# A change to a kernel

A Trainium2 kernel in Tile. Each change is traced through the code before it is run; then its result is given, and at the end why.

## The inputs

From the reference program:

~~~python
kernel_name = 'mk_prb_d2_jaxref_r8_4bf721'
~~~

The reference program's inputs, by name, type and shape:

~~~text
L0_attn_x: float32 [2, 1024, 512]
L0_attn_Wqkv: float32 [512, 384]
L0_attn_bqkv: float32 [384]
L0_attn_Wo: float32 [128, 512]
L0_attn_bo: float32 [512]
L0_ffn_W_res: float32 [16, 512]
L0_ffn_W_pre: float32 [4, 512]
L0_ffn_W_post: float32 [4, 512]
L0_ffn_H_res_base: float32 [4, 4]
L0_ffn_H_pre_base: float32 [4]
L0_ffn_H_post_base: float32 [4]
L0_ffn_gate: float32 [1]
L0_ffn_W_branch: float32 [128, 128]
L1_attn_Wq: float32 [4096, 512]
L1_attn_Wk_down: float32 [256, 512]
L1_attn_Wv_down: float32 [256, 512]
L1_attn_Wk_up: float32 [1024, 256]
L1_attn_Wv_up: float32 [1024, 256]
L1_attn_Wo: float32 [512, 4096]
L1_ffn_weight: float32 [512, 512]
L1_ffn_lora_A: float32 [8, 512, 16]
L1_ffn_lora_B: float32 [8, 16, 512]
L1_ffn_gw1: float32 [32, 512]
L1_ffn_gb1: float32 [32]
L1_ffn_ln_gamma: float32 [32]
L1_ffn_ln_beta: float32 [32]
L1_ffn_gw2: float32 [8, 32]
L1_ffn_gb2: float32 [8]
~~~

## The kernel

This version passes the check below. Parts that the changes do not touch are left out, as marked.

~~~python
import itertools
import math
from contextlib import ExitStack
import concourse.bass as bass
import concourse.tile as tile
from concourse import mybir
from concourse._compat import with_exitstack
F16 = mybir.dt.float16
F32 = mybir.dt.float32
AF = mybir.ActivationFunctionType
ALU = mybir.AluOpType
AX = mybir.AxisListType
PSUM = bass.MemoryType.PSUM
P = 128
S = 1024
NB = 2
NT = S // P
H = 512
NC = H // P
NH = 32
NG = 8
NEG = -1e+30
CAPACITY = 768.0
LN_EPS = 1e-5
RMS_EPS = 1.1920929e-07
FB, HB, PB, LB, XB, WB = 4, 3, 3, 3, 4, 5
QR = 32
NR = P // QR
LG = ((0, 1, 2, 3), (4, 5, 6, 7))
MP = (1, 3, 6, 7)
NP = (1, 3, 5, 7)
LP = ((0, 1, 2, 4, 5, 6, 7), (0,))
F0 = (((0, 1, 2, 3), (4, 5, 6, 7)), (range(0, 8),))
FP = ((0, 2, 0, 2, 0, 2, 0, 2), (1, 1, 1, 1, 1, 1, 1, 1))
X1 = 4
SH = 4
SK0, SKN, MX0, MXN, LN1 = 1, 116, 122, 74, 198
G0, G1, GL, WT, LX, LA = 16, 200, 3, 220, 231, 240
AVD, WOD = 5, 10
KVN, QN, QNN, QH = 19, 18, 24, 1
FW, FF = 212, 221
BS, BP, BV = 4, 3, 1
CQ, CV = (0, 1), (1, 0)
PSCALE = 16384.0
@with_exitstack
def tile_model(ctx: ExitStack, tc: tile.TileContext, out: bass.AP, a: dict):
    nc = tc.nc
    V, A, G = nc.vector, nc.scalar, nc.gpsimd
    const = ctx.enter_context(tc.tile_pool(name="const", bufs=1))
    sb = ctx.enter_context(tc.tile_pool(name="sb", bufs=2))
    ps = ctx.enter_context(tc.tile_pool(name="ps", bufs=2, space=PSUM))
    count = [0]
    def T(tag, shape, dt=F32, bufs=None):
        count[0] += 1
        kw = {} if bufs is None else {"bufs": bufs}
        return sb.tile(shape, dt, tag=tag, name=f"{tag}_{count[0]}", **kw)
    def C(name, shape, dt=F32):
        return const.tile(shape, dt, tag=name, name=name)
    def PP(shape=(P, 512)):
        count[0] += 1
        return ps.tile(list(shape), F32, tag="pp", name=f"pp_{count[0]}", bufs=BP)
    def bc(ap, axis, n):
        return ap.unsqueeze(axis).to_broadcast(
            [*ap.shape[:axis], n, *ap.shape[axis:]])
    PASSES = ((0, 0), (0, 1), (1, 0))
    def mm3(dst, pairs):
        n = len(pairs)
        for i, (lhs, rhs) in enumerate(pairs):
            for j, (l, r) in enumerate(PASSES):
                nc.tensor.matmul(dst, lhs(l), rhs(r),
                                 start=(i == 0 and j == 0),
                                 stop=(i == n - 1 and j == 2))
    def split_pool(stage, hl_hi, hl_lo, scale):
        G.tensor_scalar(stage, stage, scale, 1.0, ALU.mult, ALU.mult)
        G.tensor_scalar(hl_hi, stage, 1.0, 1.0, ALU.mult, ALU.mult)
        G.tensor_tensor(hl_lo, stage, hl_hi, ALU.subtract)
    def split_dve(src, hl_hi, hl_lo, scale):
        V.tensor_scalar(hl_hi, src, scale, None, ALU.mult)
        V.scalar_tensor_tensor(hl_lo, src, scale, hl_hi, ALU.mult, ALU.subtract)
    def evac(src, hl_hi, hl_lo, scale):
        A.activation(hl_hi, src, AF.Copy, scale=scale)
        return V.scalar_tensor_tensor(hl_lo, src, scale, hl_hi, ALU.mult, ALU.subtract)
# ... lines 83 to 93 left out
    acc = {}
    def load_x(b):
        for t in range(NT):
            acc[b, t] = C(f"acc{b}_{t}", [P, H])
            nc.sync.dma_start(acc[b, t], a["x"][(b * NT + t) * P:(b * NT + t + 1) * P, :])
# ... lines 99 to 101 left out
    def part0(*shape):
        n = math.prod(shape)
        v = w0[:, cut[0]:cut[0] + n]
        cut[0] += n
        return v
# ... lines 107 to 128 left out
    gs = C("gs", [P, 2])
    def split_w0a():
        evac(st_v[:, :, 128:152], wv0[:, :, 0, 128:152], wv0[:, :, 1, 128:152], 256.0)
        evac(st_v[:, :, 0:128], wv0[:, :, 0, 0:128], wv0[:, :, 1, 0:128], 8.0)
    def split_w0b():
        evac(st_qk, wqk0[:, :, 0, :], wqk0[:, :, 1, :], 8.0)
        A.activation(bqkv, bqkv, AF.Copy, scale=32.0)
        split_pool(st_o[:, 0:P], wb0[:, 0], wb0[:, 1], 32.0)
        split_pool(st_o[:, P:], wo0[:, 0], wo0[:, 1], 32.0)
        split_pool(bo_st, bo[:, 0], bo[:, 1], 32.0)
        A.activation(gs[:, 1:2], gate, AF.Exp, scale=-1.0)
        V.tensor_scalar(gs[:, 0:1], gs[:, 1:2], 1.0, 4.0, ALU.add, ALU.mult)
        V.reciprocal(gs[:, 0:1], gs[:, 0:1])
        V.tensor_tensor(gs[:, 1:2], gs[:, 1:2], gs[:, 0:1], ALU.mult)
    last_pool, last_row, last_T = [None], [None], [None]
    last_hi, last_lo, last_hm = [None], [None], [None]
    def after(*insts):
        st = ExitStack()
        for i in insts:
            st.enter_context(tc.issue_after(i.ins))
        return st
    def rsqrt(y, ve, tag):
        t = T(tag, list(ve.shape), bufs=2)
        A.activation(t, ve, AF.Ln)
        A.activation(y, t, AF.Exp, scale=-0.5)
        V.tensor_tensor(t, y, y, ALU.mult)
        V.tensor_tensor(t, t, ve, ALU.mult)
        V.tensor_scalar(t, t, -0.5, 1.5, ALU.mult, ALU.add)
        V.tensor_tensor(y, y, t, ALU.mult)
    def layernorm(b, tag):
        mv = C(f"mv{tag}{b}", [P, NT, 2])
        rs = C(f"rs{tag}{b}", [P, 3, NT])
        return mv, rs
    def layernorm_tiles(b, mv, rs, ts):
        ve = T("ve", [P, NT], bufs=2)
        sl = slice(ts[0], ts[-1] + 1)
        for t in ts:
            st = T("bnst", [P, 6], bufs=2)
            V.bn_stats(st, acc[b, t])
            V.bn_aggr(mv[:, t, :], st)
        V.tensor_scalar(ve[:, sl], mv[:, sl, 1], LN_EPS, None, ALU.add)
        rsqrt(rs[:, 0, sl], ve[:, sl], "rs")
        V.tensor_scalar(rs[:, 2, sl], rs[:, 0, sl], 4.0, None, ALU.mult)
        V.scalar_tensor_tensor(rs[:, 1, sl], mv[:, sl, 0], -1.0, rs[:, 2, sl],
                               ALU.mult, ALU.mult)
    def normed_T(b, mv, rs, t, dst, pool, tags=(("f2k", FB), ("h2k", HB))):
        xn = T(tags[0][0], [P, NC, P], bufs=tags[0][1])
        xf = xn.rearrange("p c d -> p (c d)")
        hl = T(tags[1][0], [P, NC, 2, P], F16, bufs=tags[1][1])
        if pool == 2:
            A.activation(xf, acc[b, t], AF.Identity, scale=rs[:, 2, t:t + 1], bias=rs[:, 1, t:t + 1])
        elif pool:
            G.tensor_scalar(xf, acc[b, t], rs[:, 2, t:t + 1], rs[:, 1, t:t + 1], ALU.mult, ALU.add)
        else:
            V.tensor_scalar(xf, acc[b, t], rs[:, 2, t:t + 1], rs[:, 1, t:t + 1], ALU.mult, ALU.add)
        last_hi[0] = A.activation(hl[:, :, 0, :], xn, AF.Copy)
        eng = G if pool else V
        lo = eng.tensor_tensor(hl[:, :, 1, :], xn, hl[:, :, 0, :], ALU.subtract)
        (last_pool if pool else last_lo)[0] = lo
        last_T[0] = nc.sync.dma_start_transpose(dst, hl.rearrange("p c l d -> p (c l d)"))
    def proj_T(w, xT, half):
        p = PP()
        sl = slice(4 * half, 4 * half + 4)
        mm3(p, [(lambda l, c=c: w(c, l), lambda r, c=c: xT[:, sl, 2 * c + r, :])
                for c in range(NC)])
        return p
    def rows_scores(q, K, W):
        pieces = [(0, W)] if W <= 512 else [(0, W // 2), (W // 2, W // 2)]
        got = []
        for o, w in pieces:
            count[0] += 1
            pt = ps.tile([P, 512], F32, tag="s", name=f"s_{count[0]}", bufs=BS)
            mm3(pt[:, :w], [(q, lambda r: K[:, r, o:o + w])])
            got.append((o, w, pt))
        return got
    def rows_exp(pieces, causal, scale):
        W = pieces[-1][0] + pieces[-1][1]
        Pm = T("P", [P, S], bufs=PB)
        nm = T("nm", [P, 2], bufs=4)
        last = None
        for k, (o, w, pt) in enumerate(pieces):
            first = 1.0e30 if last is None else last
            if causal and o + w == W:
                last_row[0] = V.tensor_tensor_reduce(Pm[:, o:o + w], pt[:, :w], mask[:, 512 - w:],
                                       -scale, first, ALU.add, ALU.min,
                                       nm[:, k:k + 1])
            else:
                last_row[0] = V.tensor_scalar(Pm[:, o:o + w], pt[:, :w], -scale, first,
                                ALU.mult, ALU.min, accum_out=nm[:, k:k + 1])
            last = nm[:, k:k + 1]
# ... lines 219 to 222 left out
    def rows_pad(W):
        n = -(-W // P)
        hl = T("Phl", [P, 2 * S], F16, bufs=LB)[:, :2 * n * P].rearrange("p (l k) -> p l k", l=2)
        if W < n * P:
            G.memset(hl[:, :, W:], 0.0)
        return hl
    def rows_hi(Pm, r, W, pool, hl):
        V.reciprocal(r[:, 1:2], r[:, 0:1])
        A.activation(r[:, 1:2], r[:, 1:2], AF.Copy, scale=PSCALE)
        if pool:
            A.activation(Pm[:, :W], Pm[:, :W], AF.Copy, scale=r[:, 1:2])
            A.activation(hl[:, 0, :W], Pm[:, :W], AF.Copy)
        else:
            A.activation(hl[:, 0, :W], Pm[:, :W], AF.Copy, scale=r[:, 1:2])
    def rows_lo(Pm, r, W, pool, hl, dst):
        if pool:
            G.tensor_tensor(hl[:, 1, :W], Pm[:, :W], hl[:, 0, :W], ALU.subtract)
        else:
            V.scalar_tensor_tensor(hl[:, 1, :W], Pm[:, :W], r[:, 1:2], hl[:, 0, :W],
                                   ALU.mult, ALU.subtract)
        nc.sync.dma_start_transpose(dst, hl.rearrange("p l k -> p (l k)"))
    pending = []
    def row_step(q=None, K=None, W=None, causal=None, scale=None, dst=None, pool=None):
        if q is not None:
            pieces = rows_scores(q, K, W)
        old = None
        if pending:
            old = pending.pop()
            rows_hi(*old[:5])
        if q is not None:
            pending.append((*rows_exp(pieces, causal, scale), pool, rows_pad(W), dst))
        if old:
            rows_lo(*old)
    def out_tile():
        count[0] += 1
        return ps.tile([P, 512], F32, tag="av", name=f"av_{count[0]}", bufs=BV)
    def attn_out(p, Vh, PT, nj):
        for j in range(nj):
            for k, (l, r) in enumerate(PASSES):
                nc.tensor.matmul(p, Vh(j, l), PT(r * nj + j),
                                 start=(j == 0 and k == 0),
                                 stop=(j == nj - 1 and k == 2))
    SC0 = 1.0 / (math.sqrt(128.0) * 1024.0)
    logit, Hm, sk = {}, {}, {}
    def front0(b):
        mv, rs = layernorm(b, "a")
        xT = T("xT", [P, NT, 2 * NC, P], F16, bufs=1)
        for ts in F0[b]:
            layernorm_tiles(b, mv, rs, ts)
            for t in ts:
                if b == 0:
                    tags = ("wq", 4), (("h2k", HB), ("wo", WB))[t % 2]
                    normed_T(b, mv, rs, t, xT[:, t], FP[b][t], tags)
                    if t == X1:
                        with tc.issue_after(last_T[0].ins):
                            load_x(1)
                else:
                    normed_T(b, mv, rs, t, xT[:, t], FP[b][t])
            if b == 0 and ts[0] == 0:
                split_w0a()
        lead = [x[0] for x in (last_pool, last_hi, last_lo)]
        ms = T("rms", [P, NT], bufs=2)
        V.tensor_tensor(ms, rs[:, 0], rs[:, 0], ALU.mult)
        V.tensor_tensor(ms, ms, mv[:, :, 1], ALU.mult)
        V.tensor_scalar(ms, ms, RMS_EPS, None, ALU.add)
        rf = T("rf", [P, NT], bufs=2)
        rsqrt(rf, ms, "rs")
        V.tensor_scalar(rf, rf, 1.0 / 1024.0, None, ALU.mult)
        lg = C(f"lg{b}", [P, NT, 24])
        Vh = T("V", [P, NT, 2, P], F16, bufs=2)
        for t in range(NT):
            p = PP()
            mm3(p[:, :152], [(lambda l, c=c: xT[:, t, 2 * c + l, :],
                              lambda r, c=c: wv0[:, c, r, :]) for c in range(NC)])
            V.scalar_tensor_tensor(lg[:, t, :], p[:, 128:152], rf[:, t:t + 1], base24,
                                   ALU.mult, ALU.add)
            if CV[b]:
                vf = T("y", [P, P], bufs=1)
                A.activation(vf, p[:, 0:128], AF.Copy)
                A.activation(Vh[:, t, 0, :], vf, AF.Copy)
                G.tensor_tensor(Vh[:, t, 1, :], vf, Vh[:, t, 0, :], ALU.subtract)
            else:
                evac(p[:, 0:128], Vh[:, t, 0, :], Vh[:, t, 1, :], 1.0)
        logit[b] = lg
        hh = C(f"hh{b}", [P, NT, 2, 4])
        l4 = lg[:, :, 16:24].rearrange("p t (k n) -> p t k n", k=2)
        mx = T("hmx", [P, NT, 2], bufs=1)
        V.tensor_reduce(mx, l4, AX.X, ALU.max)
        V.tensor_tensor(hh, l4, bc(mx, 3, 4), ALU.subtract)
        A.activation(hh, hh, AF.Exp)
        V.tensor_reduce(mx, hh, AX.X, ALU.add)
        V.reciprocal(mx, mx)
        V.tensor_tensor(hh, hh, bc(mx, 3, 4), ALU.mult)
        V.tensor_scalar(hh[:, :, 1, :], hh[:, :, 1, :], 1.0 / 128.0, None, ALU.mult)
        if b == 0:
            with after(*lead):
                split_w0b()
        Q = T("Q", [P, 2, S], F16, bufs=2)
        K = T("K", [P, 2, S], F16, bufs=2)
        for half in range(2):
            sl = slice(512 * half, 512 * half + 512)
            for k, dst in ((0, Q), (1, K)):
                p = proj_T(lambda c, l: wqk0[:, c, l, k * P:(k + 1) * P], xT, half)
                if CQ[b]:
                    qf = T("f2k", [P, 512], bufs=FB)
                    A.activation(qf, p, AF.Identity, bias=bqkv[:, k:k + 1])
                    A.activation(dst[:, 0, sl], qf, AF.Copy)
                    G.tensor_tensor(dst[:, 1, sl], qf, dst[:, 0, sl], ALU.subtract)
                    continue
                A.activation(dst[:, 0, sl], p, AF.Identity, bias=bqkv[:, k:k + 1])
                V.scalar_tensor_tensor(dst[:, 1, sl], p, bqkv[:, k:k + 1],
                                       dst[:, 0, sl], ALU.add, ALU.subtract)
        return Q, K, Vh, xT, hh, rs
    def branch0(b, xT, hh):
        y4s = []
        for t in range(NT):
            p = PP((P, 4, P))
            for n in range(4):
                mm3(p[:, n], [(lambda l: xT[:, t, 2 * n + l, :], lambda r: wb0[:, r, :])])
            y4 = T("wq", [P, 4, P], bufs=4)
            for n in range(4):
                A.activation(y4[:, n], p[:, n], AF.Copy, scale=hh[:, t, 0, n:n + 1])
            G.tensor_tensor(y4[:, 0:2], y4[:, 0:2], y4[:, 2:4], ALU.add)
            y = T("ysum", [P, P], bufs=8)
            G.tensor_tensor(y, y4[:, 0], y4[:, 1], ALU.add)
            y4s.append(y)
        return y4s
    def branch0_add(b, t, y4, hh):
        y = y4
        y4 = T("f2k", [P, 4, P], bufs=FB)
        G.tensor_tensor(y4, bc(y, 1, 4), bc(hh[:, t, 1, :], 2, P), ALU.mult)
        af = acc[b, t]
        G.tensor_tensor(af, af, y4.rearrange("p i c -> p (i c)"), ALU.add)
    def attn0_rows(b, half, Q, K):
        PTs = []
        for i in range(4 * half, 4 * half + 4):
            if i % 2 == 0:
                PTs.append(T("PT", [P, 2 * NT, 2, P], F16, bufs=3))
            row_step(lambda l: Q[:, l, i * P:(i + 1) * P], K, S, False, SC0, PTs[-1][:, :, i % 2],
                     i in LP[b])
        row_step()
        return PTs
    def attn0_out(b, half, Vh, PTs):
        p = out_tile()
        for k in range(2):
            attn_out(p[:, 256 * k:256 * k + 256], lambda j, l: Vh[:, j, l, :],
                     lambda n: PTs[k][:, n].rearrange("p a b -> p (a b)"), NT)
        ao = T("f2k", [P, 512], bufs=FB)
        bv = bqkv[:, 2:3]
        A.activation(ao, p, AF.Identity, bias=bv, scale=1.0 / PSCALE)
        hl = T("wo", [P, 2, 512], F16, bufs=WB)
        A.activation(hl[:, 0], ao, AF.Copy)
        G.tensor_tensor(hl[:, 1], ao, hl[:, 0], ALU.subtract)
        for q in range(4):
            t = 4 * half + q
            p = PP()
            for r in range(2):
                nc.tensor.matmul(p, row, bo[:, r], start=(r == 0), stop=False)
            for k, (l, r) in enumerate(PASSES):
                nc.tensor.matmul(p, hl[:, l, q * P:(q + 1) * P], wo0[:, r, :],
                                 start=False, stop=(k == 2))
            V.scalar_tensor_tensor(acc[b, t], p, 1.0 / 1024.0, acc[b, t], ALU.mult, ALU.add)
    def sinkhorn(b, lg, lo=0, hi=NT):
        ts = slice(lo, hi)
        if (b, 0) not in sk:
            for k, n in enumerate((16, 16, 16, 4, 4, 8)):
                sk[b, k] = T(f"sk{k}", [P, NT, n], bufs=1)
            Hm[b] = C(f"Hm{b}", [P, NT, 4, 4])
        Z, Kt, M = [sk[b, k][:, ts].rearrange("p t (i j) -> p t i j", j=4) for k in range(3)]
        aa, bb = sk[b, 3][:, ts], sk[b, 4][:, ts]
        h2 = sk[b, 5][:, ts].rearrange("p t (i j) -> p t i j", j=2)
        Hb = Hm[b][:, ts]
        f2 = lambda x: x.rearrange("p t i j -> p (t i) j")
        f1 = lambda x: x.rearrange("p t i -> p (t i)")
        cols = lambda x: x.rearrange("p t i j -> p t j i")
        def over_i(x):
            return bc(x, 2, 4)
        def over_j(x):
            return bc(f1(x), 2, 4)
        V.tensor_scalar(Z.rearrange("p t i j -> p t (i j)"), lg[:, ts, 0:16], 10.0, None, ALU.mult)
        yield
        V.tensor_reduce(aa, Z, AX.X, ALU.max)
        V.tensor_tensor(f2(Z), f2(Z), over_j(aa), ALU.subtract)
        A.activation(M, Z, AF.Exp)
        V.tensor_reduce(aa, M, AX.X, ALU.add)
        A.activation(aa, aa, AF.Ln)
        V.tensor_tensor(f2(Z), f2(Z), over_j(aa), ALU.subtract)
        V.tensor_reduce(bb, cols(Z), AX.X, ALU.max)
        V.tensor_tensor(Z, Z, over_i(bb), ALU.subtract)
        A.activation(M, Z, AF.Exp)
        V.tensor_reduce(bb, cols(M), AX.X, ALU.add)
        A.activation(bb, bb, AF.Ln)
        V.tensor_tensor(Z, Z, over_i(bb), ALU.subtract)
        A.activation(Kt, Z, AF.Exp)
        yield
        def sums(d, x, rows):
            if b == 0:
                V.tensor_reduce(d, x if rows else cols(x), AX.X, ALU.add)
            elif rows:
                G.tensor_tensor(h2, x[:, :, :, 0:2], x[:, :, :, 2:4], ALU.add)
                G.tensor_tensor(d, h2[:, :, :, 0], h2[:, :, :, 1], ALU.add)
            else:
                h3 = h2.rearrange("p t i j -> p t (i j)").rearrange("p t (k j) -> p t k j", k=2)
                G.tensor_tensor(h3, x[:, :, 0:2, :], x[:, :, 2:4, :], ALU.add)
                G.tensor_tensor(d, h3[:, :, 0, :], h3[:, :, 1, :], ALU.add)
            V.reciprocal(d, d)
        E = V if b == 0 else G
        x = Kt
        for it in range(1, 50):
            if x is not Kt:
                E.tensor_tensor(M, Kt, over_i(bb), ALU.mult)
            sums(aa, x, True)
            x = M
            if b == 0:
                yield
            E.tensor_tensor(f2(M), f2(Kt), over_j(aa), ALU.mult)
            sums(bb, M, False)
            if it == 25:
                A.activation(aa, aa, AF.Ln)
                A.activation(bb, bb, AF.Ln)
                V.tensor_tensor(f2(Z), f2(Z), over_j(aa), ALU.add)
                V.tensor_tensor(Z, Z, over_i(bb), ALU.add)
                A.activation(Kt, Z, AF.Exp)
                x = Kt
            yield
        V.tensor_tensor(M, M, over_i(bb), ALU.mult)
        V.tensor_scalar(Hb, M, gs[:, 0:1], None, ALU.mult)
        for n in range(4):
            last_hm[0] = V.tensor_scalar(Hb[:, :, n, n], Hb[:, :, n, n], gs[:, 1:2], None, ALU.add)
    def mix0_units(b, t, rs, pool):
        got = {}
        def load():
            xr = got["xr"] = T("xr", [P, H], bufs=XB)
            with after(t0):
                nc.sync.dma_start(xr, a["x"][(b * NT + t) * P:(b * NT + t + 1) * P, :])
            with tc.issue_after(p0.ins):
                G.tensor_scalar(xr, xr, rs[:, 2, t:t + 1], rs[:, 1, t:t + 1], ALU.mult, ALU.add)
        def stream(j):
            xj = got["xr"][:, j * P:(j + 1) * P]
            if pool:
                m = T("f2k", [P, H], bufs=FB)
                for i in range(NC):
                    A.activation(m[:, i * P:(i + 1) * P], xj, AF.Copy, scale=Hm[b][:, t, i, j:j + 1])
                G.tensor_tensor(acc[b, t], acc[b, t], m, ALU.add)
                return
            for i in range(NC):
                d = acc[b, t][:, i * P:(i + 1) * P]
                V.scalar_tensor_tensor(d, xj, Hm[b][:, t, i, j:j + 1], d, ALU.mult, ALU.add)
        return [load] + [lambda j=j: stream(j) for j in range(NC)]
    def mix0(b, t, rs, pool):
        for f in mix0_units(b, t, rs, pool):
            f()
    SC1 = 1.0 / (math.sqrt(128.0) * 128.0)
    xT1, cmp, last_lat = {}, {}, [None]
    def lat_weights():
        wl = T("PT", [P, 4, 2, NC, P], F16, bufs=3)
        for mc in range(4):
            st = T("f2k", [P, NC, P], bufs=FB)
            nc.gpsimd.dma_start(st, a["Wlat"][mc])
            split_pool(st, wl[:, mc, 0], wl[:, mc, 1], 32.0)
        return wl
    def lat_block(b, wl, th):
        return proj_T(lambda c, l: wl[:, l, c, :], xT1[b], th)
    def lat_evac(b, mc, th, p):
        cm = cmp[b]
        for hh in range(2):
            h = 2 * mc + hh
            for par in range(2):
                src = p[hh * 64:hh * 64 + 64, :].rearrange("p (m a e) -> p e a m", a=4, e=2)[:, par]
                dst = cm[par * 64:par * 64 + 64, :, :, h * P + 64 * th:h * P + 64 * th + 64]
                last_lat[0] = evac(src, dst[:, :, 0, :], dst[:, :, 1, :], 0.125)
    def latents(b, wl=None):
        cmp[b] = T("cmp", [P, NC, 2, S], F16, bufs=1)
        if wl is not None:
            for th in range(2):
                for mc in range(4):
                    lat_evac(b, mc, th, lat_block(b, wl[:, mc], th))
    def lat_w(mc):
        st = T("f2k", [P, NC, P], bufs=FB)
        nc.gpsimd.dma_start(st, a["Wlat"][mc])
        w1 = T("h2k", [P, 2, NC, P], F16, bufs=HB)
        split_pool(st, w1[:, 0], w1[:, 1], 32.0)
        return w1
    def load_w(tag, src, scale, bufs):
        st = T("f2k", [P, 512], bufs=FB)
        nc.gpsimd.dma_start(st, src)
        hl = T(tag, [P, 2, 512], F16, bufs=bufs)
        split_pool(st, hl[:, 0], hl[:, 1], scale)
        return hl
    def kv(b, g):
        got = {}
        def load():
            w = load_w(*(("wo",) if g + b == 0 else ("h2k",)), a["Wup"][g], 32.0, HB if g + b else WB)
            got["w"] = w.rearrange("p l (s c d) -> p l s c d", s=2, c=2)
            got["K"] = T("K", [P, 2, S], F16, bufs=2)
            got["V"] = T("V", [P, 2, NT, P], F16, bufs=2)
        def keys(half):
            w, K, cm = got["w"], got["K"], cmp[b]
            sl = slice(512 * half, 512 * half + 512)
            p = PP()
            mm3(p, [(lambda l, c=c: w[:, l, 0, c, :],
                     lambda r, c=c: cm[:, c, r, sl]) for c in range(2)])
            evac(p, K[:, 0, sl], K[:, 1, sl], 1.0 / 64.0)
        def values(half):
            w, Vh, cm = got["w"], got["V"], cmp[b]
            p = PP((P, 4, P))
            for q in range(4):
                t = 4 * half + q
                mm3(p[:, q], [(lambda l, c=c: cm[:, 2 + c, l, t * P:(t + 1) * P],
                               lambda r, c=c: w[:, r, 1, c, :]) for c in range(2)])
            sl = slice(4 * half, 4 * half + 4)
            evac(p, Vh[:, 0, sl], Vh[:, 1, sl], 1.0 / 64.0)
        fs = [load] + [lambda f=f, h=h: f(h) for f in (keys, values) for h in range(2)]
        return got, fs
    def qproj(b, w, Q, hh, half):
        p = proj_T(lambda c, l: w[:, l, c, :], xT1[b], half)
        evac(p.rearrange("p (b q) -> p b q", q=QR), Q[:, 0, :, hh, :], Q[:, 1, :, hh, :], 0.125)
    def wo_block(b, t, ao, wos, last):
        p = PP()
        mm3(p, [(lambda l, h=h: ao[:, l, h, :],
                 lambda r, h=h: wos[h][:, r, :]) for h in range(4)])
        V.scalar_tensor_tensor(acc[b, t], p, 1.0 / 256.0, acc[b, t], ALU.mult, ALU.add)
        if last:
            nc.scalar.dma_start(out[(b * NT + t) * P:(b * NT + t + 1) * P, :], acc[b, t])
    def group_av(Vh, PT, c, k, p):
        attn_out(p.rearrange("p (h b q) -> p b h q", h=4, q=QR)[:, 2 * k:2 * k + 2].rearrange(
                     "p b h q -> p h b q"), lambda j, l: Vh[:, l, j, :],
                 lambda n: PT[:, n].rearrange("p b (h q) -> p h b q", q=QR), c + 1)
        if k == 0:
            return None
        ao = T("ao", [P, 2, 4, P], F16, bufs=2)
        hi, lo = [ao[:, l].rearrange("p h q -> p (h q)") for l in range(2)]
        evac(p, hi, lo, 1.0 / PSCALE)
        return ao
    qw = {}
    def load_q(g, hh):
        n = 4 * (g % NG) + hh
        qw[g, hh] = load_w("wq", a["Wq"][n], 32.0, 4).rearrange("p l (c d) -> p l c d", c=NC)
    def layer1_attn(kv0, start, extra):
        N, NS = NB * NG, S // QR
        fill = {}
        def at(g, s, f):
            g, s = g + s // NS, s % NS
            fill.setdefault((g, s), []).append(f)
        kvs, Qs, PTs, avs, aos, wos = [{} for _ in range(6)]
        def q_unit(g, u):
            half, hh = divmod(u, 4)
            if hh == 0:
                Qs[g, half] = T("Q", [P, 2, NS // 2, 4, QR], F16, bufs=2)
            qproj(g // NG, qw[g, hh], Qs[g, half], hh, half)
        def load_wo(g, hh):
            n = 4 * (g % NG) + hh
            wos[g, hh] = load_w("wo", a["WoT"][n * P:(n + 1) * P, :], 32.0, WB)
        def av(g, c, k):
            if k == 0:
                avs[g, c] = out_tile()
            aos[g, c] = group_av(kvs[g]["V"], PTs[g, 2 * c + k], c, k, avs[g, c])
        def wo(g, c):
            wo_block(g // NG, c, aos[g, c], [wos[g, h] for h in range(4)], g % NG == NG - 1)
        kvs[0], fs = kv0
        for f in fs[1:]:
            f()
        for u in range(4):
            q_unit(0, u)
        start()
        for hh in range(4):
            load_wo(0, hh)
        for g in range(N):
            if g + 1 < N:
                new = (g + 1) % NG == 0
                kvs[g + 1], fs = kv((g + 1) // NG, (g + 1) % NG)
                for k, f in enumerate(fs):
                    at(g, KVN + 2 * k if new else 1 + 4 * k, f)
                for hh in range(4):
                    at(g, 6 + 4 * hh, lambda g=g, hh=hh: load_q(g + 1, hh))
                for u in range(4):
                    at(g, QNN + 2 * u if new else QN + 4 * u, lambda g=g, u=u: q_unit(g + 1, u))
                for hh in range(4):
                    at(g, 34 + 2 * hh, lambda g=g, hh=hh: load_wo(g + 1, hh))
            for u in range(4):
                at(g, QH + (1 if (g + 1) % NG == 0 else 3) * u, lambda g=g, u=u: q_unit(g, 4 + u))
            for c in range(NT):
                for k in range(2):
                    at(g, 4 * c + 2 * k + AVD, lambda g=g, c=c, k=k: av(g, c, k))
                at(g, 4 * c + WOD, lambda g=g, c=c: wo(g, c))
        for k, fs in extra.items():
# ... lines 609 to 624 left out
    def gating_w():
        st = T("f2k", [P, NC, 32], bufs=FB)
        nc.gpsimd.dma_start(st, a["gw1T"])
        hl = C("gw1", [P, NC, 2, 32], F16)
        split_dve(st, hl[:, :, 0, :], hl[:, :, 1, :], 32.0)
        return hl
    def gating_h(h, t, gw1, xt):
        p = PP()[:, :32]
        mm3(p, [(lambda l, c=c: xt[:, 2 * c + l, :],
                 lambda r, c=c: gw1[:, c, r, :]) for c in range(NC)])
        V.scalar_tensor_tensor(h[:, t], p, 1.0 / 128.0, gb1, ALU.mult, ALU.add)
# ... lines 636 to 638 left out
        rs = T("grs", [P, NT], bufs=1)
# ... lines 640 to 698 left out
    def ffn_w():
        w = T("cmp", [P, 6, 2, H], F16, bufs=1)
        parts = [(a["WmT"][c * P:(c + 1) * P, :], 64.0) for c in range(NC)]
        parts += [(a["loraA"], 4.0), (a["loraB"], 16.0)]
        for k, (src, scale) in enumerate(parts):
            st = T("f2k", [P, H], bufs=FB)
            nc.gpsimd.dma_start(st, src)
            split_pool(st, w[:, k, 0], w[:, k, 1], scale)
            ffw["ABCDEF"[k]] = w[:, k]
    def ffn_block(b, t):
        xT = xT1[b]
        pa = PP()
        la = ffw["E"].rearrange("p l (c d) -> p l c d", c=NC)
        mm3(pa[:, :P], [(lambda l, c=c: xT[:, t, 2 * c + l, :],
                         lambda r, c=c: la[:, r, c, :]) for c in range(NC)])
        tw = T("tw", [P, 8, 16], bufs=1)
        V.scalar_tensor_tensor(tw, pa[:, :P].rearrange("p (e r) -> p e r", r=16), 1.0 / 16.0,
                               bc(wts[b][:, t, :], 2, 16), ALU.mult, ALU.mult)
        hl = T("twhl", [P, 2, P], F16, bufs=1)
        split_dve(tw.rearrange("p e r -> p (e r)"), hl[:, 0], hl[:, 1], 1.0)
        tT = T("twT", [P, 2, P], F16, bufs=1)
        nc.sync.dma_start_transpose(tT, hl.rearrange("p l d -> p (l d)"))
        p = PP()
        mm3(p, [(lambda l, c=c: xT[:, t, 2 * c + l, :],
                 lambda r, c=c: ffw["ABCD"[c]][:, r, :]) for c in range(NC)]
            + [(lambda l: tT[:, l, :], lambda r: ffw["F"][:, r, :])])
        V.scalar_tensor_tensor(acc[b, t], p, 1.0 / 256.0, acc[b, t], ALU.mult, ALU.add)
    f0, ln1 = {}, {}
    f0[0] = front0(0)
    p0, t0 = last_pool[0], last_T[0]
    for _ in itertools.zip_longest(*[sinkhorn(0, logit[0], lo, lo + SH)
                                     for lo in range(0, NT, SH)]):
        pass
    hm0 = last_hm[0]
    with tc.issue_after(last_pool[0].ins):
        wl = lat_weights()
    y4s = branch0(0, *f0[0][3:5])
    for t in range(NT):
        branch0_add(0, t, y4s[t], f0[0][4])
    for half in range(2):
        attn0_out(0, half, f0[0][2], attn0_rows(0, half, *f0[0][:2]))
    f0[1] = front0(1)
    y4s = branch0(1, *f0[1][3:5])
    def attn0_1():
        for half in range(2):
            with after(hm0):
                PT = attn0_rows(1, half, *f0[1][:2])
            attn0_out(1, half, f0[1][2], PT)
    def new_xT(b):
        xT1[b] = T("xT", [P, NT, 2 * NC, P], F16, bufs=1)
    def xT_tile(b, t, pool):
        normed_T(b, *ln1[b], t, xT1[b][:, t], pool)
    def tile_of(b, t):
        d = T("h2k", [P, 2 * NC, P], F16, bufs=HB)
        normed_T(b, *ln1[b], t, d, True, (("f2k", FB), ("xr", XB)))
        return d
    for hh in range(4):
        load_q(0, hh)
    kv0 = kv(0, 0)
    kv0[1][0]()
    new_xT(0)
    ln1[0] = layernorm(0, "b")
    for k, ts in enumerate(LG):
        for t in ts:
            mix0(0, t, f0[0][5], t in MP)
        layernorm_tiles(0, *ln1[0], ts)
        for t in ts:
            xT_tile(0, t, t in NP)
    latents(0, wl)
    gw1 = gating_w()
    chain = sinkhorn(1, logit[1])
    with tc.issue_after(last_lat[0].ins):
        next(chain)
    def late_norm():
        ln1[1] = layernorm(1, "b")
        layernorm_tiles(1, *ln1[1], range(NT))
    extra = {}
    def put(h, s, f):
        s += NT * h
        extra.setdefault((s // (S // QR), s % (S // QR)), []).append(f)
    def chain_step():
        with tc.issue_after(last_row[0].ins):
            next(chain, None)
    for k in range(51):
        put(0, SK0 + k * SKN // 51, chain_step)
    for t in range(NT):
        for k, f in enumerate(mix0_units(1, t, f0[1][5], True)):
            put(0, MX0 + MXN * (4 * t + max(k - 1, 0)) // 32, f)
    for t in range(NT):
        put(1, 2 * t, lambda t=t: branch0_add(1, t, y4s[t], f0[1][4]))
    hs, gates, dts, lw = {}, {}, {}, {}
    def gate_start(b):
        hs[b] = T("xr", [P, NT, 32], bufs=XB)
        gates[b] = gating(b, hs[b])
    def gate_step(b):
        next(gates[b], None)
    for b, s in ((0, G0), (1, G1)):
        put(0, s, lambda b=b: gate_start(b))
        for t in range(NT):
            if b == 0:
                put(0, s + t, lambda t=t: gating_h(hs[0], t, gw1, xT1[0][:, t]))
            else:
                put(0, s + t, lambda t=t: dts.update({t: tile_of(1, t)}))
                put(0, s + t + GL, lambda t=t: gating_h(hs[1], t, gw1, dts[t]))
        for k in range(10):
            put(0, s + NT + GL + k, lambda b=b: gate_step(b))
    put(0, LN1, late_norm)
    put(0, WT, weights_of)
    put(0, LX, lambda: new_xT(1))
    for t in range(NT):
        put(0, LX + t, lambda t=t: xT_tile(1, t, t % 2 == 1))
    def lat_unit(mc, th):
        if mc + th == 0:
            latents(1)
        lat_evac(1, mc, th, lat_block(1, lw[mc], th))
    for mc in range(4):
        put(0, LA + 2 * mc - 4, lambda mc=mc: lw.update({mc: lat_w(mc)}))
        for th in range(2):
            put(0, LA + 2 * mc + th, lambda mc=mc, th=th: lat_unit(mc, th))
    put(0, FW, ffn_w)
    put(58, 2, ffn_w)
    for t in range(NT):
        put(0, FF + t, lambda t=t: ffn_block(0, t))
        put(60, 2 * t, lambda t=t: ffn_block(1, t))
    layer1_attn(kv0, attn0_1, extra)
def kernel(**inputs):
    import numpy as np
    import concourse.bacc as bacc
    from concourse.bass_utils import run_bass_kernel_spmd
    g = {k: np.asarray(v) for k, v in inputs.items()}
    c = np.ascontiguousarray
    kd = g["L1_attn_Wk_down"].reshape(NG, 32, H)
    vd = g["L1_attn_Wv_down"].reshape(NG, 32, H)
    lat = np.concatenate([kd, vd], axis=1).reshape(4, P, NC, P)
    res = np.concatenate([g["L0_ffn_W_res"], g["L0_ffn_W_pre"], g["L0_ffn_W_post"]]).T
    up = np.stack([g["L1_attn_Wk_up"].reshape(NG, P, 2, P),
                   g["L1_attn_Wv_up"].reshape(NG, P, 2, P)])
    arrays = {
        "x": g["L0_attn_x"].reshape(NB * S, H),
        "Wvr": np.concatenate([g["L0_attn_Wqkv"][:, 256:384], res], axis=1)
        .reshape(NC, P, 152).transpose(1, 0, 2).reshape(P, -1),
        "Wqk": g["L0_attn_Wqkv"][:, 0:256].reshape(NC, P, 256).transpose(1, 0, 2).reshape(P, -1),
        "bqkv": g["L0_attn_bqkv"].reshape(3, P).T,
        "Wbo": np.concatenate([g["L0_ffn_W_branch"], g["L0_attn_Wo"]], axis=1),
        "bo": g["L0_attn_bo"],
        "consts": np.concatenate([g[n].reshape(-1) for n in (
            "L0_ffn_H_res_base", "L0_ffn_H_pre_base", "L0_ffn_H_post_base", "L0_ffn_gate",
            "L1_ffn_gb1", "L1_ffn_ln_gamma", "L1_ffn_ln_beta", "L1_ffn_gb2", "L1_ffn_gw2")]),
        "Wq": g["L1_attn_Wq"].reshape(NH, P, NC, P).transpose(0, 3, 2, 1).reshape(NH, P, H),
        "Wlat": lat.transpose(0, 3, 2, 1),
        "Wup": up.transpose(1, 4, 0, 3, 2).reshape(NG, P, H),
        "WoT": g["L1_attn_Wo"].T,
        "WmT": g["L1_ffn_weight"].T,
        "loraA": g["L1_ffn_lora_A"].transpose(1, 0, 2).reshape(NC, P, P).transpose(1, 0, 2).reshape(P, H),
        "loraB": g["L1_ffn_lora_B"].reshape(P, H),
        "gw1T": g["L1_ffn_gw1"].reshape(32, NC, P).transpose(2, 1, 0),
    }
    nc = bacc.Bacc("TRN2", target_bir_lowering=False, num_devices=1)
    feed, aps = {}, {}
    for name, v in arrays.items():
        feed[f"in_{name}"] = c(v)
        aps[name] = nc.dram_tensor(f"in_{name}", feed[f"in_{name}"].shape, F32,
                                   kind="ExternalInput").ap()
    out = nc.dram_tensor("out_0", (NB * S, H), F32, kind="ExternalOutput").ap()
    with tile.TileContext(nc, schedule_with_timeline_sim=True) as tc:
        tile_model(tc, out, aps)
    r = run_bass_kernel_spmd(nc, [feed], core_ids=[0])
    return r.results[0]["out_0"].reshape(NB, S, H)
~~~

## The check

Each version is built for the chip and then run in the instruction-level simulator with its race detector on. The run must end, and the outputs must be finite and agree with the reference within bounds. A version can fail by a data race, a semaphore race, a deadlock, NaN or inf, wrong values, a read of memory that it has not written, or a refusal by the build. The simulator fills memory that was never written with NaN and refuses most reads of bytes that still belong to an earlier tile. Tile gives a tile its slot at its first write; tiles of one tag take their slots in the order in which the code first writes them, while other ready work may be reordered; a deadlock over slots is found when the kernel is built.

## Change 1, to the kernel above

~~~diff
--- before.py
+++ after.py
@@ -28,19 +28,19 @@
 NR = P // QR
 LG = ((0, 1, 2, 3), (4, 5, 6, 7))
 MP = (1, 3, 6, 7)
-NP = (1, 3, 5, 7)
+NP = (2, 2, 2, 2, 0, 2, 0, 2)
 LP = ((0, 1, 2, 4, 5, 6, 7), (0,))
 F0 = (((0, 1, 2, 3), (4, 5, 6, 7)), (range(0, 8),))
-FP = ((0, 2, 0, 2, 0, 2, 0, 2), (1, 1, 1, 1, 1, 1, 1, 1))
-X1 = 4
-SH = 4
+FP = ((0, 2, 0, 2, 0, 2, 0, 2), (2, 2, 2, 2, 2, 2, 2, 2))
+X1 = 7
+CA, CB, CC = 5, 1, 2
 SK0, SKN, MX0, MXN, LN1 = 1, 116, 122, 74, 198
 G0, G1, GL, WT, LX, LA = 16, 200, 3, 220, 231, 240
 AVD, WOD = 5, 10
 KVN, QN, QNN, QH = 19, 18, 24, 1
 FW, FF = 212, 221
 BS, BP, BV = 4, 3, 1
-CQ, CV = (0, 1), (1, 0)
+CQ, CV = (0, 1), (0, 0)
 PSCALE = 16384.0
 @with_exitstack
 def tile_model(ctx: ExitStack, tc: tile.TileContext, out: bass.AP, a: dict):
@@ -192,12 +192,14 @@
         mm3(p, [(lambda l, c=c: w(c, l), lambda r, c=c: xT[:, sl, 2 * c + r, :])
                 for c in range(NC)])
         return p
+    def srow():
+        count[0] += 1
+        return ps.tile([P, 512], F32, tag="s", name=f"s_{count[0]}", bufs=BS)
     def rows_scores(q, K, W):
         pieces = [(0, W)] if W <= 512 else [(0, W // 2), (W // 2, W // 2)]
         got = []
         for o, w in pieces:
-            count[0] += 1
-            pt = ps.tile([P, 512], F32, tag="s", name=f"s_{count[0]}", bufs=BS)
+            pt = srow()
             mm3(pt[:, :w], [(q, lambda r: K[:, r, o:o + w])])
             got.append((o, w, pt))
         return got
@@ -264,7 +266,7 @@
                                  stop=(j == nj - 1 and k == 2))
     SC0 = 1.0 / (math.sqrt(128.0) * 1024.0)
     logit, Hm, sk = {}, {}, {}
-    def front0(b):
+    def front0(b, between=lambda: None):
         mv, rs = layernorm(b, "a")
         xT = T("xT", [P, NT, 2 * NC, P], F16, bufs=1)
         for ts in F0[b]:
@@ -278,6 +280,7 @@
                             load_x(1)
                 else:
                     normed_T(b, mv, rs, t, xT[:, t], FP[b][t])
+                    between()
             if b == 0 and ts[0] == 0:
                 split_w0a()
         lead = [x[0] for x in (last_pool, last_hi, last_lo)]
@@ -291,7 +294,7 @@
         lg = C(f"lg{b}", [P, NT, 24])
         Vh = T("V", [P, NT, 2, P], F16, bufs=2)
         for t in range(NT):
-            p = PP()
+            p = PP() if t % 2 or b else srow()
             mm3(p[:, :152], [(lambda l, c=c: xT[:, t, 2 * c + l, :],
                               lambda r, c=c: wv0[:, c, r, :]) for c in range(NC)])
             V.scalar_tensor_tensor(lg[:, t, :], p[:, 128:152], rf[:, t:t + 1], base24,
@@ -303,6 +306,7 @@
                 G.tensor_tensor(Vh[:, t, 1, :], vf, Vh[:, t, 0, :], ALU.subtract)
             else:
                 evac(p[:, 0:128], Vh[:, t, 0, :], Vh[:, t, 1, :], 1.0)
+            between()
         logit[b] = lg
         hh = C(f"hh{b}", [P, NT, 2, 4])
         l4 = lg[:, :, 16:24].rearrange("p t (k n) -> p t k n", k=2)
@@ -333,7 +337,7 @@
                 V.scalar_tensor_tensor(dst[:, 1, sl], p, bqkv[:, k:k + 1],
                                        dst[:, 0, sl], ALU.add, ALU.subtract)
         return Q, K, Vh, xT, hh, rs
-    def branch0(b, xT, hh):
+    def branch0(b, xT, hh, between):
         y4s = []
         for t in range(NT):
             p = PP((P, 4, P))
@@ -346,6 +350,7 @@
             y = T("ysum", [P, P], bufs=8)
             G.tensor_tensor(y, y4[:, 0], y4[:, 1], ALU.add)
             y4s.append(y)
+            between()
         return y4s
     def branch0_add(b, t, y4, hh):
         y = y4
@@ -353,13 +358,14 @@
         G.tensor_tensor(y4, bc(y, 1, 4), bc(hh[:, t, 1, :], 2, P), ALU.mult)
         af = acc[b, t]
         G.tensor_tensor(af, af, y4.rearrange("p i c -> p (i c)"), ALU.add)
-    def attn0_rows(b, half, Q, K):
+    def attn0_rows(b, half, Q, K, between=lambda: None):
         PTs = []
         for i in range(4 * half, 4 * half + 4):
             if i % 2 == 0:
                 PTs.append(T("PT", [P, 2 * NT, 2, P], F16, bufs=3))
             row_step(lambda l: Q[:, l, i * P:(i + 1) * P], K, S, False, SC0, PTs[-1][:, :, i % 2],
                      i in LP[b])
+            between()
         row_step()
         return PTs
     def attn0_out(b, half, Vh, PTs):
@@ -382,16 +388,13 @@
                 nc.tensor.matmul(p, hl[:, l, q * P:(q + 1) * P], wo0[:, r, :],
                                  start=False, stop=(k == 2))
             V.scalar_tensor_tensor(acc[b, t], p, 1.0 / 1024.0, acc[b, t], ALU.mult, ALU.add)
-    def sinkhorn(b, lg, lo=0, hi=NT):
-        ts = slice(lo, hi)
-        if (b, 0) not in sk:
-            for k, n in enumerate((16, 16, 16, 4, 4, 8)):
+    def sinkhorn(b, lg):
+        for k, n in enumerate((16, 16, 16, 4, 4, 8)):
+            if b == 1 or k not in (1, 5):
                 sk[b, k] = T(f"sk{k}", [P, NT, n], bufs=1)
-            Hm[b] = C(f"Hm{b}", [P, NT, 4, 4])
-        Z, Kt, M = [sk[b, k][:, ts].rearrange("p t (i j) -> p t i j", j=4) for k in range(3)]
-        aa, bb = sk[b, 3][:, ts], sk[b, 4][:, ts]
-        h2 = sk[b, 5][:, ts].rearrange("p t (i j) -> p t i j", j=2)
-        Hb = Hm[b][:, ts]
+        Hb = Hm[b] = C(f"Hm{b}", [P, NT, 4, 4])
+        Z, M = [sk[b, k].rearrange("p t (i j) -> p t i j", j=4) for k in (0, 2)]
+        aa, bb = sk[b, 3], sk[b, 4]
         f2 = lambda x: x.rearrange("p t i j -> p (t i) j")
         f1 = lambda x: x.rearrange("p t i -> p (t i)")
         cols = lambda x: x.rearrange("p t i j -> p t j i")
@@ -399,7 +402,7 @@
             return bc(x, 2, 4)
         def over_j(x):
             return bc(f1(x), 2, 4)
-        V.tensor_scalar(Z.rearrange("p t i j -> p t (i j)"), lg[:, ts, 0:16], 10.0, None, ALU.mult)
+        V.tensor_scalar(Z.rearrange("p t i j -> p t (i j)"), lg[:, :, 0:16], 10.0, None, ALU.mult)
         yield
         V.tensor_reduce(aa, Z, AX.X, ALU.max)
         V.tensor_tensor(f2(Z), f2(Z), over_j(aa), ALU.subtract)
@@ -413,30 +416,55 @@
         V.tensor_reduce(bb, cols(M), AX.X, ALU.add)
         A.activation(bb, bb, AF.Ln)
         V.tensor_tensor(Z, Z, over_i(bb), ALU.subtract)
+        chain = chain_dve if b == 0 else chain_pool
+        yield from chain(b, Z, M, aa, bb, over_i, over_j, f2)
+        V.tensor_scalar(Hb, M, gs[:, 0:1], None, ALU.mult)
+        for n in range(4):
+            last_hm[0] = V.tensor_scalar(Hb[:, :, n, n], Hb[:, :, n, n], gs[:, 1:2], None, ALU.add)
+    def chain_pool(b, Z, M, aa, bb, over_i, over_j, f2):
+        Kt = sk[b, 1].rearrange("p t (i j) -> p t i j", j=4)
+        h2 = sk[b, 5].rearrange("p t (i j) -> p t i j", j=2)
+        h3 = h2.rearrange("p t i j -> p t (i j)").rearrange("p t (k j) -> p t k j", k=2)
         A.activation(Kt, Z, AF.Exp)
+        x = Kt
         yield
-        def sums(d, x, rows):
-            if b == 0:
-                V.tensor_reduce(d, x if rows else cols(x), AX.X, ALU.add)
-            elif rows:
-                G.tensor_tensor(h2, x[:, :, :, 0:2], x[:, :, :, 2:4], ALU.add)
-                G.tensor_tensor(d, h2[:, :, :, 0], h2[:, :, :, 1], ALU.add)
-            else:
-                h3 = h2.rearrange("p t i j -> p t (i j)").rearrange("p t (k j) -> p t k j", k=2)
-                G.tensor_tensor(h3, x[:, :, 0:2, :], x[:, :, 2:4, :], ALU.add)
-                G.tensor_tensor(d, h3[:, :, 0, :], h3[:, :, 1, :], ALU.add)
-            V.reciprocal(d, d)
-        E = V if b == 0 else G
-        x = Kt
         for it in range(1, 50):
             if x is not Kt:
-                E.tensor_tensor(M, Kt, over_i(bb), ALU.mult)
-            sums(aa, x, True)
+                G.tensor_tensor(M, Kt, over_i(bb), ALU.mult)
+            G.tensor_tensor(h2, x[:, :, :, 0:2], x[:, :, :, 2:4], ALU.add)
+            G.tensor_tensor(aa, h2[:, :, :, 0], h2[:, :, :, 1], ALU.add)
             x = M
-            if b == 0:
-                yield
-            E.tensor_tensor(f2(M), f2(Kt), over_j(aa), ALU.mult)
-            sums(bb, M, False)
+            yield
+            V.reciprocal(aa, aa)
+            G.tensor_tensor(f2(M), f2(Kt), over_j(aa), ALU.mult)
+            G.tensor_tensor(h3, x[:, :, 0:2, :], x[:, :, 2:4, :], ALU.add)
+            G.tensor_tensor(bb, h3[:, :, 0, :], h3[:, :, 1, :], ALU.add)
+            yield
+            V.reciprocal(bb, bb)
+            if it == 25:
+                A.activation(aa, aa, AF.Ln)
+                A.activation(bb, bb, AF.Ln)
+                V.tensor_tensor(f2(Z), f2(Z), over_j(aa), ALU.add)
+                V.tensor_tensor(Z, Z, over_i(bb), ALU.add)
+                A.activation(Kt, Z, AF.Exp)
+                x = Kt
+        V.tensor_tensor(M, M, over_i(bb), ALU.mult)
+    def chain_dve(b, Z, M, aa, bb, over_i, over_j, f2):
+        cols = M.rearrange("p t i j -> p t j i")
+        Kt = srow()[:, :NT * 16].rearrange("p (t i j) -> p t i j", i=4, j=4)
+        A.activation(Kt, Z, AF.Exp)
+        x = Kt
+        yield
+        for it in range(1, 50):
+            if x is not Kt:
+                V.tensor_tensor(M, Kt, over_i(bb), ALU.mult)
+            V.tensor_reduce(aa, x, AX.X, ALU.add)
+            V.reciprocal(aa, aa)
+            x = M
+            yield
+            V.tensor_tensor(f2(M), f2(Kt), over_j(aa), ALU.mult)
+            V.tensor_reduce(bb, cols, AX.X, ALU.add)
+            V.reciprocal(bb, bb)
             if it == 25:
                 A.activation(aa, aa, AF.Ln)
                 A.activation(bb, bb, AF.Ln)
@@ -446,32 +474,35 @@
                 x = Kt
             yield
         V.tensor_tensor(M, M, over_i(bb), ALU.mult)
-        V.tensor_scalar(Hb, M, gs[:, 0:1], None, ALU.mult)
-        for n in range(4):
-            last_hm[0] = V.tensor_scalar(Hb[:, :, n, n], Hb[:, :, n, n], gs[:, 1:2], None, ALU.add)
-    def mix0_units(b, t, rs, pool):
+    def mix0_units(b, t, rs, pool, y=None, hh=None):
         got = {}
         def load():
             xr = got["xr"] = T("xr", [P, H], bufs=XB)
             with after(t0):
                 nc.sync.dma_start(xr, a["x"][(b * NT + t) * P:(b * NT + t + 1) * P, :])
+            if b == 0:
+                A.activation(xr, xr, AF.Identity, scale=rs[:, 2, t:t + 1], bias=rs[:, 1, t:t + 1])
+                return
             with tc.issue_after(p0.ins):
                 G.tensor_scalar(xr, xr, rs[:, 2, t:t + 1], rs[:, 1, t:t + 1], ALU.mult, ALU.add)
+        n = NC if y is None else NC + 1
         def stream(j):
-            xj = got["xr"][:, j * P:(j + 1) * P]
+            xj = y if j == NC else got["xr"][:, j * P:(j + 1) * P]
+            by = [hh[:, t, 1, i:i + 1] if j == NC else Hm[b][:, t, i, j:j + 1] for i in range(NC)]
             if pool:
                 m = T("f2k", [P, H], bufs=FB)
                 for i in range(NC):
-                    A.activation(m[:, i * P:(i + 1) * P], xj, AF.Copy, scale=Hm[b][:, t, i, j:j + 1])
+                    A.activation(m[:, i * P:(i + 1) * P], xj, AF.Copy, scale=by[i])
                 G.tensor_tensor(acc[b, t], acc[b, t], m, ALU.add)
                 return
+            if j == 0:
+                got["d"] = PP()
             for i in range(NC):
-                d = acc[b, t][:, i * P:(i + 1) * P]
-                V.scalar_tensor_tensor(d, xj, Hm[b][:, t, i, j:j + 1], d, ALU.mult, ALU.add)
-        return [load] + [lambda j=j: stream(j) for j in range(NC)]
-    def mix0(b, t, rs, pool):
-        for f in mix0_units(b, t, rs, pool):
-            f()
+                sl = slice(i * P, (i + 1) * P)
+                src = acc[b, t] if j == 0 else got["d"]
+                dst = acc[b, t] if j == n - 1 else got["d"]
+                V.scalar_tensor_tensor(dst[:, sl], xj, by[i], src[:, sl], ALU.mult, ALU.add)
+        return [load] + [lambda j=j: stream(j) for j in range(n)]
     SC1 = 1.0 / (math.sqrt(128.0) * 128.0)
     xT1, cmp, last_lat = {}, {}, [None]
     def lat_weights():
@@ -491,12 +522,8 @@
                 src = p[hh * 64:hh * 64 + 64, :].rearrange("p (m a e) -> p e a m", a=4, e=2)[:, par]
                 dst = cm[par * 64:par * 64 + 64, :, :, h * P + 64 * th:h * P + 64 * th + 64]
                 last_lat[0] = evac(src, dst[:, :, 0, :], dst[:, :, 1, :], 0.125)
-    def latents(b, wl=None):
+    def latents(b):
         cmp[b] = T("cmp", [P, NC, 2, S], F16, bufs=1)
-        if wl is not None:
-            for th in range(2):
-                for mc in range(4):
-                    lat_evac(b, mc, th, lat_block(b, wl[:, mc], th))
     def lat_w(mc):
         st = T("f2k", [P, NC, P], bufs=FB)
         nc.gpsimd.dma_start(st, a["Wlat"][mc])
@@ -580,11 +607,7 @@
         def wo(g, c):
             wo_block(g // NG, c, aos[g, c], [wos[g, h] for h in range(4)], g % NG == NG - 1)
         kvs[0], fs = kv0
-        for f in fs[1:]:
-            f()
-        for u in range(4):
-            q_unit(0, u)
-        start()
+        start(fs[1:], lambda u: q_unit(0, u))
         for hh in range(4):
             load_wo(0, hh)
         for g in range(N):
@@ -726,19 +749,21 @@
     f0, ln1 = {}, {}
     f0[0] = front0(0)
     p0, t0 = last_pool[0], last_T[0]
-    for _ in itertools.zip_longest(*[sinkhorn(0, logit[0], lo, lo + SH)
-                                     for lo in range(0, NT, SH)]):
-        pass
+    wl = lat_weights()
+    chain0 = sinkhorn(0, logit[0])
+    def adv(n):
+        for _ in range(n):
+            next(chain0, None)
+    adv(3)
+    PTs = attn0_rows(0, 0, *f0[0][:2], lambda: adv(CA))
+    ys0 = branch0(0, *f0[0][3:5], lambda: adv(CB))
+    attn0_out(0, 0, f0[0][2], PTs)
+    PTs = attn0_rows(0, 1, *f0[0][:2], lambda: adv(CA))
+    attn0_out(0, 1, f0[0][2], PTs)
+    f0[1] = front0(1, lambda: adv(CC))
+    y4s = branch0(1, *f0[1][3:5], lambda: adv(CB))
+    adv(200)
     hm0 = last_hm[0]
-    with tc.issue_after(last_pool[0].ins):
-        wl = lat_weights()
-    y4s = branch0(0, *f0[0][3:5])
-    for t in range(NT):
-        branch0_add(0, t, y4s[t], f0[0][4])
-    for half in range(2):
-        attn0_out(0, half, f0[0][2], attn0_rows(0, half, *f0[0][:2]))
-    f0[1] = front0(1)
-    y4s = branch0(1, *f0[1][3:5])
     def attn0_1():
         for half in range(2):
             with after(hm0):
@@ -759,16 +784,26 @@
     new_xT(0)
     ln1[0] = layernorm(0, "b")
     for k, ts in enumerate(LG):
-        for t in ts:
-            mix0(0, t, f0[0][5], t in MP)
+        units = [mix0_units(0, t, f0[0][5], t in MP, ys0[t], f0[0][4]) for t in ts]
+        for fs in itertools.zip_longest(*units):
+            for f in fs:
+                f()
         layernorm_tiles(0, *ln1[0], ts)
         for t in ts:
-            xT_tile(0, t, t in NP)
-    latents(0, wl)
+            xT_tile(0, t, NP[t])
+    def start(kvf, q):
+        latents(0)
+        for mc in range(4):
+            lat_evac(0, mc, 0, lat_block(0, wl[:, mc], 0))
+        for u in range(4):
+            q(u)
+        for mc in range(4):
+            lat_evac(0, mc, 1, lat_block(0, wl[:, mc], 1))
+        for f in kvf:
+            f()
+        attn0_1()
     gw1 = gating_w()
     chain = sinkhorn(1, logit[1])
-    with tc.issue_after(last_lat[0].ins):
-        next(chain)
     def late_norm():
         ln1[1] = layernorm(1, "b")
         layernorm_tiles(1, *ln1[1], range(NT))
@@ -779,8 +814,8 @@
     def chain_step():
         with tc.issue_after(last_row[0].ins):
             next(chain, None)
-    for k in range(51):
-        put(0, SK0 + k * SKN // 51, chain_step)
+    for k in range(100):
+        put(0, SK0 + k * SKN // 100, chain_step)
     for t in range(NT):
         for k, f in enumerate(mix0_units(1, t, f0[1][5], True)):
             put(0, MX0 + MXN * (4 * t + max(k - 1, 0)) // 32, f)
@@ -820,7 +855,7 @@
     for t in range(NT):
         put(0, FF + t, lambda t=t: ffn_block(0, t))
         put(60, 2 * t, lambda t=t: ffn_block(1, t))
-    layer1_attn(kv0, attn0_1, extra)
+    layer1_attn(kv0, start, extra)
 def kernel(**inputs):
     import numpy as np
     import concourse.bacc as bacc
~~~

### Trace

1. The hunks in order.
 - Constants: `NP`, `FP`, `X1`, `CV` change; `CA, CB, CC` are new; `SH` goes.
 - `srow()` names the PSUM tile of tag "s", `BS` = 4 slots.
 - `front0` gains `between`, and even `t` of batch 0 takes tag "s" for its V projection.
 - `branch0` and `attn0_rows` gain `between`. The context line `T("ysum", [P, P], bufs=8)` is unchanged.
 - `sinkhorn` is no longer split by tile range; it hands over to `chain_dve` (Kt in PSUM, tag "s") or `chain_pool` (Kt and h2 in SBUF).
 - `mix0_units` gains `y` and `hh`, a fifth stream, and a PSUM scratch tile `got["d"] = PP()`, tag "pp", 3 slots.
 - `latents` loses its weights; `layer1_attn` calls `start(fs[1:], ...)`.
 - The main order is rewritten: the `branch0_add(0, ...)` loop is gone and `ys0` is read in the mix; `next(chain)` is gone and 100 `chain_step` calls replace 51.

2. Operands of `chain_dve`. `V.tensor_tensor(M, Kt, over_i(bb), ALU.mult)` has one PSUM tensor and one SBUF tensor. The Trainium skill's PSUM page allows VectorE at most one tensor input from PSUM, so this is legal. `A.activation(Kt, Z, AF.Exp)` writes fp32, a 4-byte dtype. Kt spans 8·16 = 128 fp32 = 512 bytes, within one bank. No GpSimd instruction touches this Kt. Legal.

3. Slots of tag "s". Does Kt, held until `adv(200)`, starve the rows? Four slots less one leaves three. A row writes two pieces of 512, each released by its `rows_exp` reader. The next row can begin with the third slot and go on as earlier pieces are read. The even V tiles of `front0(0)` are written before Kt and read by `lg` and `evac`. No cycle comes from this tag.

4. Operands of the new `stream`. `V.scalar_tensor_tensor(dst[:, sl], xj, by[i], src[:, sl], ...)` reads `xj` from SBUF and `got["d"]` from PSUM, again one PSUM input, with fp32 output. For j = 0 the source is `acc`, for j = 1..3 it is `d`, and for j = 4 the destination is `acc`. With n = 5 each 128-column part of `d` is written before it is read. The arithmetic equals the removed `branch0_add`: y times `hh[:, t, 1, i]`, added to acc.

5. Lifetimes of tag "ysum". `ys0 = branch0(0, ...)` first-writes eight tiles, ys0[0] to ys0[7], filling all 8 slots. Formerly `branch0_add(0, t, y4s[t], ...)` read each before the second batch. Now their only readers are the units `mix0_units(0, t, f0[0][5], t in MP, ys0[t], f0[0][4])`, at `j == NC`. Those units come after `y4s = branch0(1, ...)`, which first-writes eight more tiles of the same tag. The first y of batch 1 must therefore wait until some mix unit of batch 0 has read its `ys0[t]`. Can the scheduler run that mix early, since it has no data dependence on batch 1's branch? This depends on the slots the mix itself needs.

6. What batch 1's branch holds while blocked. At t = 0, `p = PP(...)` is written, four activations fill `y4` (tag "wq", 4 slots), the pair add runs, and `G.tensor_tensor(y, y4[:, 0], y4[:, 1], ALU.add)` waits for a ysum slot. That add is the last reader of `y4`, so its wq slot stays held. For t = 1, 2, 3 the same happens: all four wq slots are held. At t = 4 the matmuls fill a pp slot, but the activations need a fifth wq slot. At t = 5 and 6 two more pp slots fill. With `BP` = 3 all pp slots are now held, and t = 7 waits for one.

7. Mix without pool, t = 0, 2, 4, 5. The first instruction of stream 0 writes `got["d"] = PP()`. Tiles of one tag are first written in code order, so `d` of t = 0 comes after the `p` of batch 1's t = 7, which is itself waiting. The held pp slots are released only by activations waiting for wq, and wq only by the ysum adds. So ys0[0], ys0[2], ys0[4], ys0[5] cannot be read at stream 4.

8. Mix with pool, t = 1, 3, 6, 7. These write `m = T("f2k", [P, H], bufs=FB)`, 4 slots, before the last stream can run on acc in order. Code between `branch0(1)` and the mix includes `for hh in range(4): load_q(0, hh)`. Each takes an f2k `st` and splits it into `T("wq", ..., bufs=4)`. Those wq tiles come after y4 of t = 4..7 in tag order, so their `split_pool` stops at `hl_hi`, and each `st` keeps its f2k slot. Four loads hold all four f2k slots; `kv0[1][0]()` asks for a fifth. Every `m` of the mix is later still. Stream 4 also writes its own `m`, so ys0[1], ys0[3], ys0[6], ys0[7] stay unread too.

9. Is there an outside release? The only readers of `ys0` are those units. `chain0` can finish under `adv(200)` and give Hm[0], since it needs neither ysum, wq, pp nor f2k; that does not free any of these tags. `lat_weights` takes f2k and "PT" tiles earlier, and these stages are released by their own splits. PT has 3 slots, `wl` takes one, and each half takes two released by `attn0_out`, so that tag does not help or hurt. The cycle is closed: ysum waits on the mix, the mix on pp or f2k, those on wq, and wq on ysum. It does not depend on engine timing.

10. `chain_pool` steps for batch 1. Yields: one after Z, one after Kt, two in each of 49 trips, 1 + 1 + 98 = 100. The removed line gave one advance and `for k in range(100)` gives 100. The hundredth advance stops at the hundredth yield, after the last bb sum. The final `V.tensor_scalar(Hb, M, ...)` would need a 101st. The former count was 51 yields with 1 + 51 advances, enough to finish. No printed line advances `chain` again; part of `layer1_attn` is left out. So `Hm[1]` is never written in the printed code, yet `mix0_units(1, ...)` reads it as scale from step 122: an unwritten read.

11. Remaining places. `start` calls `latents(0)` before `lat_evac`; queries of half 0 need latents' xT only; `kvf` follows both halves of `cmp`. `hm0` is read after `adv(200)`, so it is set. `p0` is the last `split_pool`-free Pool product of `front0(0)`, set because `FP[0]` has pool entries. These close.

12. Weighing. Two faults stand. The slot cycle of steps 5 to 9 holds on every schedule and is met when slots are assigned at the build. The missing last advance of step 10 leaves `Hm[1]` unwritten, in a kernel whose build cannot complete anyway. The forecast is a deadlock over slots, with the unwritten `Hm[1]` as the runner-up.

Verdict before the run: it deadlocks (chance of passing: 3 in 100).

### Result

The version deadlocked.

~~~text
DeadlockException: Deadlock detected!
Tile xr_273_1990 (needed by I-1991, InstDMACopy from kernel.py::482) is waiting for a slot of tag 'xr' of pool 'sb' (bufs=4); all of that tag's slots are held by xr_243_1829, xr_244_1832, xr_245_1835, xr_246_1838.
Tile ysum_208_1588 (needed by I-1589, InstTensorTensor from kernel.py::351) is waiting for a slot of tag 'ysum' of pool 'sb' (bufs=8); all of that tag's slots are held by ysum_100_726, ysum_103_750, ysum_106_774, ysum_109_798, ysum_112_822, ysum_115_846, ysum_94_678, ysum_97_702.
Tile wq_219_1678 (needed by I-1679, InstActivation from kernel.py::348) is waiting for a slot of tag 'wq' of pool 'sb' (bufs=4); all of that tag's slots are held by wq_207_1582, wq_210_1606, wq_213_1630, wq_216_1654.
Tile pp_227_1737 (needed by I-1738, InstMatmult from kernel.py::70) is waiting for a slot of tag 'pp' of pool 'ps' (bufs=3); all of that tag's slots are held by pp_218_1665, pp_221_1689, pp_224_1713.
Tile f2k_238_1818 (needed by I-1819, InstDMACopy from kernel.py::535) is waiting for a slot of tag 'f2k' of pool 'sb' (bufs=4); all of that tag's slots are held by f2k_230_1794, f2k_232_1800, f2k_234_1806, f2k_236_1812.
Tile av_381_2705 (needed by I-2706, InstMatmult from kernel.py::264) is waiting for a slot of tag 'av' of pool 'ps' (bufs=1); all of that tag's slots are held by av_348_2541.
If the tiles on a line above must be live at the same time, raise bufs= for their tag or give some of them another tag.
  line 898, in kernel: with tile.TileContext(nc, schedule_with_timeline_sim=True) as tc:
~~~

## Trying a fix

Steps 5 to 9 found it: ysum_208 finds eight ysum slots held by unread `ys0`, and wq_219, pp_227 and f2k_238 close the cycle. `ys0` needs other storage: one 4096-byte "P" slot holds all eight. Step 10's missing advance is mended too.

~~~diff
--- before.py
+++ after.py
@@ -340,4 +340,6 @@
     def branch0(b, xT, hh, between):
         y4s = []
+        if b == 0:
+            ys = T("P", [P, S], bufs=PB).rearrange("p (t c) -> p t c", t=NT)
         for t in range(NT):
             p = PP((P, 4, P))
@@ -348,5 +350,5 @@
                 A.activation(y4[:, n], p[:, n], AF.Copy, scale=hh[:, t, 0, n:n + 1])
             G.tensor_tensor(y4[:, 0:2], y4[:, 0:2], y4[:, 2:4], ALU.add)
-            y = T("ysum", [P, P], bufs=8)
+            y = T("ysum", [P, P], bufs=8) if b else ys[:, t]
             G.tensor_tensor(y, y4[:, 0], y4[:, 1], ALU.add)
             y4s.append(y)
@@ -815,6 +817,6 @@
         with tc.issue_after(last_row[0].ins):
             next(chain, None)
-    for k in range(100):
-        put(0, SK0 + k * SKN // 100, chain_step)
+    for k in range(101):
+        put(0, SK0 + k * SKN // 101, chain_step)
     for t in range(NT):
         for k, f in enumerate(mix0_units(1, t, f0[1][5], True)):
~~~

Batch 1 alone now fills the eight ysum slots, so its wq and pp tiles drain and the mix can read `ys0`. No space is added. The risk is tag "P": one of three slots stays held until the mix, and rows need two, the pending row and the new one. The 101st advance falls at step 115, before the mix at 122, and writes `Hm[1]`. A fault in left-out lines remains possible. Chance of passing: 85 in 100.

The patched version passed the check.

The run confirms that the cycle is gone and the rest passes in the simulator; the patched version was not run on a chip. The patch cures the fault. It gives up one of three "P" slots from `branch0(0, ...)` to the mix, which leaves the two that the rows need. The two slots of tag "ao", 2048 bytes each and first used in the printed code by `group_av`, could also hold the eight sums. The 101st advance was not tested alone, so its need is recounted, not proven.

## Why change 1 failed

The rule, from the check's text and the message: a tile takes its slot at its first write, in code order within the tag, and waits there until an earlier holder has had its last use. Before the change the loop `branch0_add(0, t, y4s[t], ...)` read batch 0's eight sums before `front0(1)`. Each slot was thus free again when batch 1's sums were first written.

On a chip. The build stops while the instructions are being ordered, so no program exists and nothing reaches a chip.

The trace in hindsight. The forecast was right. Steps 5 to 8 decided it, and they hold: the message's holders match their counts one for one. The trace did not foresee the "xr" and "av" lines, which follow from the same cycle: the mix's second group of loads waits for its first, and an attention output waits for the stalled tags.

Step 10's second fault was never seen in a run, since the build of the failing version stopped first. Recounted, batch 1's chain has 1 + 1 + 98 = 100 yields, so it needs 101 advances, and the printed lines give 100. The patched version makes 101 and passes. Step 10 rested in part on the left-out lines of `layer1_attn`.

To carry over. When a change moves the last reader of a full tag behind later first writes of the same tag, trace which other tags the stalled writers hold, and whether the reader itself needs one of those. When yields are added to a generator, recount its advances: to run the code after the last yield takes one more than the yields.
